# Two-layer graph network with aggregation over a dense adjacency matrix

A Trainium2 kernel in raw Bass, and a series of changes to it. Each change is traced through the code, then its result is given.

The kernel walks over strips of 1024 nodes; for each adjacency group VectorE makes masks and most row sums, TensorE forms ranks and layer-0 sums, and ScalarE turns ranks into codes. Early blocks store their codes in DRAM through `store_codes`, while direct blocks multiply with `support` at once into `part_ps`. The end work of a strip (`x1_sum`, `h1_part`, `support_hi`, `residue`, `support_lo`) is interleaved with the first block of the next strip, or, for the last strip, with the first products of the last phase. A last phase reloads the stored codes, decodes them on ScalarE and VectorE, multiplies them into `o_ps`, copies the sums out with `sums_out`, merges the parts into `agg_ps` and adds `x_all` in `result`. Counting semaphores such as `l1_done`, `o_dve` and `fin_ps` order the engines.

## The inputs

The reference program's inputs, by name, type and shape:

~~~text
x: float32 [8192, 64]
adj: float32 [8192, 8192]
L0_gnn_W: float32 [64, 128]
L1_gnn_weight: float32 [64, 64]
L1_gnn_bias: float32 [64]
~~~

## The kernel

This version passes the check below. Parts that the changes do not touch are left out, as marked.

~~~python
from contextlib import ExitStack
import concourse.bass as bass
from concourse import mybir
ALU = mybir.AluOpType
ACT = mybir.ActivationFunctionType
AX_X = mybir.AxisListType.X
RMAX = bass.bass_isa.ReduceOp.max
F32 = mybir.dt.float32
BF16 = mybir.dt.bfloat16
F16 = mybir.dt.float16
U8 = mybir.dt.uint8
I16 = mybir.dt.int16
P = 128
F = 64
CHUNK = 512
STRIP = 2 * CHUNK
TILES = STRIP // P
GROUP = 4
SLOTS = 4
SUMS_AT = 2
MERGE_AT = 2
RESULT_AT = 1
MAX_NEIGH = 100
EPS = 1e-5
SUPPORT_SCALE = 512.0
LO_SCALE = 2048.0
CODE_UNIT = 128.0
UNSCALE = 2.0 ** (127 - MAX_NEIGH) / SUPPORT_SCALE
PE_SUMS = 2
SQUARES_FROM = 2
DVE_SHARE = 2560
def build_program(nc, x_t, adj_t, w_t, weight, bias, out_t):
    strips, groups = adj_t.shape[0], adj_t.shape[1]
    tiles = groups * GROUP
    blocks = groups // SLOTS
    assert groups % SLOTS == 0 and blocks >= 2 and strips >= 2 and tiles == strips * TILES
    ends = [tiles * e // 64 for e in (64, 56, 48, 32, 16, 0)]
    pieces = [(ends[q + 1], ends[q]) for q in range(5)]
    def direct_blocks(s):
        return min(blocks - 1, s * TILES // (GROUP * SLOTS))
    runs = []
    for s in range(strips):
# ... lines 43 to 51 left out
    BLOCK_TILES = GROUP * SLOTS
    def loop(engine, first, end, body):
        if end - first == 1:
            body(first)
        elif end > first:
            with engine.Fori(first, end) as i:
                body(i)
    codes = nc.dram_tensor("codes", (strips * groups, P, GROUP * STRIP), U8, kind="Internal").ap()
    adj_groups = adj_t.rearrange("s g p c -> (s g) p c")
    with ExitStack() as ctx:
        def sb(name, shape, dt):
            return ctx.enter_context(nc.sbuf_tensor(name, shape, dt))
        def psum(name):
            return ctx.enter_context(nc.psum_tensor(name, [P, CHUNK], F32))
        def sem(name):
            return ctx.enter_context(nc.semaphore(name))
# ... lines 68 to 104 left out
        part_ps = ctx.enter_context(nc.psum_tensor("part", [P, STRIP], F32))
# ... lines 106 to 131 left out
        neigh_ready = sem("neigh_ready")
        deg_ready = sem("deg_ready")
        ht_ps = sem("ht_ps")
        agg_done = sem("agg_done")
        ht_ready = sem("ht_ready")
        lin_done = sem("lin_done")
        h1_ready = sem("h1_ready")
        h1t_ps = sem("h1t_ps")
        h1t_ready = sem("h1t_ready")
        sup_done = sem("sup_done")
        hi_done = sem("hi_done")
        res_ready = sem("res_ready")
        lo_done = sem("lo_done")
        part_ready = sem("part_ready")
        part_done = sem("part_done")
        x1b_ready = sem("x1b_ready")
        var_ready = sem("var_ready")
        std_ready = sem("std_ready")
        own_done = sem("own_done")
        dve_step = sem("dve_step")
        dec_dve = sem("dec_dve")
        dec_act = sem("dec_act")
        l1_done = sem("l1_done")
        o_act = sem("o_act")
        o_dve = sem("o_dve")
        fin_ps = sem("fin_ps")
        y_ready = sem("y_ready")
        feat_o = [neigh_t, deg_part[:, 0:CHUNK]]
        def mask_at(g, k):
            return mask[:, g % 2, k, :]
        LN_STEPS = 9
        def temporaries(count):
            room = support[:].rearrange("p t f -> p (t f)").bitcast(F32)
            return [room[:, q * count * F:(q + 1) * count * F].rearrange("p (t f) -> p t f", f=F) for q in range(2)]
        block = ctx.enter_context(nc.Block())
        @block.sync
        def _(sp):
            def wait(semaphore, count):
                sp.wait_ge(semaphore, count)
                sp.sem_inc(sp_waits, 1)
            for q, (t0, t1) in enumerate(pieces):
                sp.dma_start(x_all[:, t0:t1, :], x_t[:, t0:t1, :]).then_inc(x_in[q], 16)
                if 1 <= q <= SLOTS:
                    sp.dma_start(adj[:, q - 1, :], adj_groups[q - 1]).then_inc(adj_in[q - 1], 16)
            sp.wait_ge(consts, 1)
            for half in range(2):
                rows = slice(half * F, half * F + F)
                sp.dma_start(w1[rows, half, :], w_t[0:F, :]).then_inc(par_in, 16)
                sp.dma_start(w2[rows, half, :], w_t[F:2 * F, :]).then_inc(par_in, 16)
                sp.dma_start(wn[rows, half, :], weight).then_inc(par_in, 16)
            sp.dma_start(bias_bc[:], bias.partition_broadcast(P)).then_inc(par_in, 16)
            def load_block(s, b):
                for g in range(SLOTS):
                    n = s * groups + b * SLOTS + g
                    wait(mask_ready, n - SLOTS + 1)
                    if not isinstance(n, int) or n >= SLOTS + PE_SUMS:
                        wait(deg_added, n - SLOTS + 1 - PE_SUMS)
                    wait(l0_done, n - SLOTS + 1)
                    sp.dma_start(adj[:, g, :], adj_groups[n]).then_inc(adj_in[g], 16)
            load_block(0, 1)
            sp.wait_ge(h_ready, len(pieces))
            sp.dma_start(h_strip[:], h_all[:, 0:TILES, :]).then_inc(hs_in, 16)
            loop(sp, 2, blocks, lambda b: load_block(0, b))
            with sp.Fori(1, strips) as s:
                load_block(s, 0)
                wait(ht_ps, s)
                sp.dma_start(h_strip[:], h_all[:, bass.ds(s * TILES, TILES), :]).then_inc(hs_in, 16)
                loop(sp, 1, blocks, lambda b: load_block(s, b))
            total = strips * groups
# ... lines 201 to 219 left out
            for q in range(SLOTS):
                sp.wait_ge(code_out[q], 16 * stored_total)
            for s0, s1, direct, stored0, _ in runs[1:]:
                stored = blocks - direct
                def codes_of(s):
                    before = (s - s0) * stored + stored0
                    load_codes(s, 0, stored, before, False)
                    loop(sp, 1, stored, lambda b: load_codes(s, b, stored, before, False))
                loop(sp, s0, s1, codes_of)
            last = strips - 1
            sp.wait_ge(y_ready, strips)
            sp.dma_start(out_t[:, last * TILES:, :], t_a[:] if last % 2 == 0 else t_c[:]).then_inc(last_done, 16)
            sp.wait_ge(last_done, 16)
        @block.gpsimd
        def _(pool):
            steps = [0]
            def link(ins):
                steps[0] += 1
                ins.then_inc(pool_chain, 1)
                pool.wait_ge(pool_chain, steps[0])
            def diagonal(t, value, base):
                link(nc.gpsimd.affine_select(out=t, in_=t, compare_op=ALU.not_equal, fill=value, base=base,
                                             pattern=[[-1, t.shape[1]]], channel_multiplier=1))
# ... lines 243 to 266 left out
            for half in range(2):
                pool.wait_ge(out_done[half], 16 * ((strips - half) // 2))
        @block.tensor
        def _(pe):
            def rank(s, b, g, k, first, start):
# ... lines 272 to 275 left out
                for c in range(2):
# ... lines 277 to 283 left out
                    nc.tensor.matmul(rank_ps[c][:], here[:], mask_at(g, k)[:, cols], start=start, stop=True,
                                     skip_group_check=True).then_inc(rank_done, 1)
            def l0(s, b, g, k, first, start, opening_sums):
                n = s * groups + b * SLOTS + g
# ... lines 288 to 292 left out
                for c in range(2):
                    cols = slice(k * STRIP + c * CHUNK, k * STRIP + (c + 1) * CHUNK)
                    if opening_sums and g < PE_SUMS:
                        ins = nc.tensor.matmul(agg_ps[F * c:F * c + F, :], ones[:], adj[:, g, cols],
                                               start=g == 0 and k == 0, stop=True, skip_group_check=True)
                        if g == PE_SUMS - 1 and k == GROUP - 1 and c == 1:
                            ins.then_inc(pe_sums_done, 1)
                    ins = nc.tensor.matmul(l0_ps[F * c:F * c + F, :], h_slot[:, g, GROUP - 1 - k, :],
                                           adj[:, g, cols], start=start, stop=True, skip_group_check=True)
                if k == GROUP - 1:
                    ins.then_inc(l0_done, 1)
            def in_half(t):
                return slice((t % 4) * P, (t % 4 + 1) * P)
            def in_pair(t):
                return slice((t // 2) * P, (t // 2 + 1) * P)
            def transposes(nodes):
                for t in range(0, TILES, 2):
                    ins = nc.tensor.matmul(tr_ps[:, in_pair(t)], nodes[:, t:t + 2, :].rearrange("p t f -> p (t f)"), ident[:],
                                           start=True, stop=True)
                return ins
            def pair_products(out, matrix):
                for t in range(0, TILES, 2):
                    ins = nc.tensor.matmul(out[:, t * F:(t + 2) * F], feat_t[:, in_pair(t)],
                                           matrix[:].rearrange("p a f -> p (a f)"), start=True, stop=True)
                return ins
            def end_products(s):
                pe.wait_ge(hs_in, 16 * s)
                ins = transposes(h_strip)
                ins.then_inc(ht_ps, 1)
                pe.wait_ge(neigh_ready, s)
                for t in range(TILES // 2):
                    both = agg_ps[:].rearrange("p (half t f) -> p half t f", half=2, f=F)[:, :, t, :]
                    ins = nc.tensor.matmul(both, neigh_t[:, in_half(t)], w2[:], start=True, stop=True)
                ins.then_inc(agg_done, 1)
            def end_linear(s):
                pe.wait_ge(deg_ready, s)
# ... lines 329 to 332 left out
                for t in range(TILES):
                    nc.tensor.matmul(deg_ps[:, t:t + 1], deg_part[:, t * P:(t + 1) * P], ones[:, 0:1],
                                     start=True, stop=True, skip_group_check=True)
                    if isinstance(s, int) and s == 1:
                        nc.tensor.matmul(deg_ps[:, t:t + 1], pe_sums[:, in_half(t)], half_ones[:, t // 4:t // 4 + 1],
                                         start=False, stop=True, skip_group_check=True)
                pe.wait_ge(ht_ready, s)
                ins = pair_products(lin_ps, w1)
                ins.then_inc(lin_done, 1)
            def end_h1t(s):
                pe.wait_ge(h1_ready, s)
                ins = transposes(t_c)
                ins.then_inc(h1t_ps, 1)
            def end_support(s):
                pe.wait_ge(h1t_ready, s)
                ins = pair_products(sup_ps, wn)
                ins.then_inc(sup_done, 1)
            def end_partial(s):
                pe.wait_ge(part_ready, s)
                for c in range(2):
                    nc.tensor.matmul(tr_ps[F * c:F * c + F, :], merge[:], partial_t[:, c * CHUNK:(c + 1) * CHUNK],
                                     start=True, stop=True, skip_group_check=True)
                pe.wait_ge(x1b_ready, s)
                for t in range(TILES // 2):
                    both = t_b[:, 2 * t:2 * t + 2, :].rearrange("p t f -> p (t f)")
                    ins = nc.tensor.matmul(tr_ps[:, in_half(t)], both, ident[:], start=False, stop=True, skip_group_check=True)
                ins.then_inc(part_done, 1)
            end_at = {(0, 0): [end_products], (0, 2): [end_linear], (2, 1): [end_h1t], (2, 3): [end_support, end_partial]}
            def clear_direct():
                for c in range(2):
                    nc.tensor.matmul(part_ps[:, c * CHUNK:(c + 1) * CHUNK], zeros[:, 0:P], zeros[:],
                                     start=True, stop=True, skip_group_check=True).then_inc(part_used, 1)
            def l1_direct(s, b, g, k, opening):
                step = 2 * (GROUP * (s * groups + b * SLOTS + g) + k)
                parts = support_of(b * -BLOCK_TILES + (tiles - 1 - g * GROUP - k))
                for c in range(2):
                    cols = slice(c * CHUNK, (c + 1) * CHUNK)
                    if opening and c == 0:
                        pe.wait_ge(part_ready, s)
                    pe.wait_ge(relu_done, step + c + 1)
                    ins = nc.tensor.matmul(part_ps[:, cols], parts, w_direct[:, k % 2, cols],
                                           start=opening, stop=True, skip_group_check=True)
                ins.then_inc(part_used, 1)
            def support_of(tile):
                return support[:, bass.ds(tile, 1), :].rearrange("p a f -> p (a f)")
            def sweep_block(s, b, first, start, direct=False, open_direct=False):
                for g in range(SLOTS):
                    for k in range(GROUP):
                        opening = start and g == 0 and k == 0
                        rank(s, b, g, k, first, opening)
                        l0(s, b, g, k, first, opening, first and start)
                        if direct:
                            l1_direct(s, b, g, k, open_direct and g == 0 and k == 0)
                        if start and not first:
                            for part in end_at.get((g, k), []):
                                part(s)
            pe.wait_ge(consts, 1)
            for s0, s1, direct, _, _ in runs:
                def strip(s):
                    first = s0 == 0
                    sweep_block(s, 0, first, True)
                    loop(pe, 1, blocks - direct, lambda b: sweep_block(s, b, first, False))
                    if direct:
                        pe.wait_ge(lo_done, s)
                        sweep_block(s, blocks - direct, False, False, True, True)
                        loop(pe, blocks - direct + 1, blocks, lambda b: sweep_block(s, b, False, False, True))
                    elif first:
                        clear_direct()
# ... lines 401 to 405 left out
            def product_group(s, b, g, stored, before, start):
# ... lines 407 to 411 left out
                for k in reversed(range(GROUP)):
                    tile = b * BLOCK_TILES + (tiles - stored * BLOCK_TILES + g * GROUP + (GROUP - 1 - k))
                    for c in range(2):
                        ins = nc.tensor.matmul(o_ps[s % 2][c], support_of(tile),
                                               w[:, k * STRIP + c * CHUNK:k * STRIP + (c + 1) * CHUNK],
                                               start=start and g == 0 and k == GROUP - 1, stop=True,
                                               skip_group_check=True)
                ins.then_inc(l1_done, 1)
            def product_block(s, b, stored, before, start):
                if start and s == 1:
                    pe.wait_ge(part_ready, strips)
                elif start:
                    pe.wait_ge(o_act, s - 1)
                    pe.wait_ge(o_dve, s - 1)
                for g in range(SLOTS):
                    product_group(s, b, g, stored, before, start)
                    if start and g == MERGE_AT:
                        merge_parts(s)
            def merge_parts(s):
                pe.wait_ge(o_act, s)
                pe.wait_ge(o_dve, s)
                for c in range(2):
                    ins = nc.tensor.matmul(agg_ps[F * c:F * c + F, :], merge[:], feat_o[c][:], start=True, stop=True)
                ins.then_inc(fin_ps, 1)
            pe.wait_ge(relu_done, 2 * tiles * strips)
            pe.wait_ge(lo_done, strips - 1)
            end_products(strips)
            for m in range(groups):
                if m == groups - TILES // GROUP:
                    pe.wait_ge(lo_done, strips)
                product_group(0, m // SLOTS, m % SLOTS, blocks, 0, m == 0)
                for part in end_late.get(m, []):
                    part(strips)
            for s in range(1, strips):
                product_block(s, 0, stored_in[s], stored_before[s], True)
                loop(pe, 1, stored_in[s], lambda b: product_block(s, b, stored_in[s], stored_before[s], False))
            merge_parts(strips)
        @block.scalar
        def _(act):
            def relu(s, b, g, k):
                n = s * groups + b * SLOTS + g
                step = 2 * (GROUP * n + k)
                for c in range(2):
                    act.wait_ge(rank_done, step + c + 1)
                    nc.scalar.activation(code[:, g, k, c * CHUNK:(c + 1) * CHUNK], rank_ps[c][:], ACT.Relu
                                         ).then_inc(relu_done, 1)
            def relu_direct(s, b, g, k, direct, before):
                step = 2 * (GROUP * (s * groups + b * SLOTS + g) + k)
                nth = (b - (blocks - direct)) * BLOCK_TILES + (g * GROUP + k)
                act.wait_ge(part_used, before * BLOCK_TILES + nth + 1)
                for c in range(2):
                    act.wait_ge(rank_done, step + c + 1)
                    nc.scalar.activation(w_direct[:, k % 2, c * CHUNK:(c + 1) * CHUNK].bitcast(I16), rank_ps[c][:],
                                         ACT.Relu, scale=CODE_UNIT).then_inc(relu_done, 1)
            def store_codes(s, b, g):
                n = s * groups + b * SLOTS + g
                act.wait_ge(relu_done, 2 * GROUP * (n + 1))
                act.dma_start(codes[n], code[:, g].rearrange("p k i -> p (k i)")).then_inc(code_out[g], 16)
            def partial_copy(s, before):
                act.wait_ge(part_used, 2 + before * BLOCK_TILES)
                nc.scalar.activation(partial_t[:], part_ps[:], ACT.Copy).then_inc(part_ready, 1)
            def move_h(s, b, g, first, start):
                n = s * groups + b * SLOTS + g
                if first:
                    tile = tiles - GROUP * (n + 1) if isinstance(n, int) and n < 3 * SLOTS else 0
                    act.wait_ge(h_ready, min(q + 1 for q in range(len(pieces)) if pieces[q][0] <= tile))
                if not (first and start and g < SLOTS):
                    act.wait_ge(l0_done, n - SLOTS + 1)
                wrapped = (tiles - GROUP * g) - b * BLOCK_TILES
                nc.scalar.activation(h_slot[:, g % SLOTS], h_wrap[:, bass.ds(wrapped, GROUP), :], ACT.Copy
                                     ).then_inc(h_moved, 1)
            def neigh_copy(s):
                act.wait_ge(l0_done, s * groups)
                nc.scalar.activation(neigh_t[:], l0_ps[:], ACT.Copy).then_inc(neigh_ready, 1)
            def ht_copy(s):
                act.wait_ge(ht_ps, s)
                nc.scalar.activation(feat_t[:], tr_ps[:], ACT.Relu).then_inc(ht_ready, 1)
            def h1t_copy(s):
                act.wait_ge(h1t_ps, s)
                nc.scalar.activation(feat_t[:], tr_ps[:], ACT.Relu).then_inc(h1t_ready, 1)
            def parts_of(s, part):
                return support[:, bass.ds((s - 1) * TILES, TILES), part * F:(part + 1) * F]
            def std(norm, count):
                act.wait_ge(var_ready, norm)
                nc.scalar.activation(st[:, 4, 0:count], st[:, 3, 0:count], ACT.Sqrt).then_inc(std_ready, 1)
            def x1_std(s):
                std(s + len(pieces), TILES)
            def support_hi(s):
                act.wait_ge(sup_done, s)
                nc.scalar.activation(parts_of(s, 0), sup_ps[:].rearrange("p (t f) -> p t f", f=F), ACT.Copy
                                     ).then_inc(hi_done, 1)
            def support_lo(s):
                act.wait_ge(res_ready, s)
                nc.scalar.activation(parts_of(s, 1), t_a[:], ACT.Copy, scale=LO_SCALE).then_inc(lo_done, 1)
            end_at = {(0, 1): ht_copy, (1, 2): x1_std, (2, 2): h1t_copy, (3, 0): support_hi, (3, 2): support_lo}
            def sweep_block(s, b, first, start, before, stored_before):
                if start and not first:
                    neigh_copy(s)
                for g in range(SLOTS):
                    if not (first and start):
                        act.wait_ge(code_out[g], (stored_before + b) * 16)
                    for k in range(GROUP):
                        relu(s, b, g, k)
                        if k == 2:
                            move_h(s, b, g + 1, first, start)
                        if first and isinstance(b, int) and (b * SLOTS + g, k) in squares_at:
                            piece_squares(squares_at[b * SLOTS + g, k])
                        if first and isinstance(b, int) and (b * SLOTS + g, k) in x_std_at:
                            piece_std(x_std_at[b * SLOTS + g, k])
                        if first and start and g * GROUP + k == PE_SUMS * GROUP:
                            act.wait_ge(pe_sums_done, 1)
                            nc.scalar.activation(pe_sums, agg_ps[:], ACT.Copy, scale=1.0 / F).then_inc(pe_sums_ready, 1)
                        if start and not first:
                            if (g, k) == (1, 1):
                                partial_copy(s, before)
                            if (g, k) in end_at:
                                end_at[g, k](s)
                    store_codes(s, b, g)
            def direct_block(s, b, direct, before):
                for g in range(SLOTS):
                    for k in range(GROUP):
                        relu_direct(s, b, g, k, direct, before)
                        if k == 2:
                            move_h(s, b, g + 1, False, False)
            def piece_squares(q):
                count = pieces[q][1] - pieces[q][0]
                centred, squares = temporaries(count)
                act.wait_ge(dve_step, q * LN_STEPS + 1 - (q - SQUARES_FROM) + 3)
                nc.scalar.activation(squares, centred, ACT.Square).then_inc(squares_ready, 1)
            def piece_std(q):
                std(q + 1, pieces[q][1] - pieces[q][0])
# ... lines 543 to 547 left out
                def strip(s):
                    first = s0 == 0
                    before = (s - s0) * direct + direct0
                    stored_before = (s - s0) * (blocks - direct) + stored0
                    sweep_block(s, 0, first, True, before, stored_before)
                    if first:
                        sweep_block(s, 1, True, False, before, stored_before)
                    loop(act, 2 if first else 1, blocks - direct,
                         lambda b: sweep_block(s, b, first, False, before, stored_before))
                    loop(act, blocks - direct, blocks, lambda b: direct_block(s, b, direct, before))
# ... lines 558 to 560 left out
            end_late = {6: x1_std, 9: h1t_copy, 11: support_hi, 13: support_lo}
            def sums_out(s, done):
                act.wait_ge(l1_done, done)
                if s > 1:
                    act.wait_ge(fin_ps, s - 1)
                nc.scalar.activation(feat_o[0][:], rank_ps[0][:] if s % 2 else part_ps[:, 0:CHUNK], ACT.Copy
                                     ).then_inc(o_act, 1)
            def decode(b, g, before):
                m = (before + b) * SLOTS + g
                act.wait_ge(code_in[g], (before + b + 1) * 16)
                act.wait_ge(l1_done, m - SLOTS + 1)
                cols = slice(DVE_SHARE, GROUP * STRIP)
                nc.scalar.activation(adj[:, g, 2 * STRIP:4 * STRIP].bitcast(I16)[:, cols],
                                     adj[:, g, 0:STRIP].bitcast(U8)[:, cols], ACT.Copy, scale=CODE_UNIT
                                     ).then_inc(dec_act, 1)
# ... lines 576 to 588 left out
            for q in range(SLOTS):
                act.wait_ge(code_out[q], 16 * stored_total)
        @block.vector
        def _(dve):
            def per_tile(col, count=TILES):
                return st[:, col, 0:count].unsqueeze(2).to_broadcast([P, count, F])
            def centre(src, centred, count, done):
                nc.vector.tensor_reduce(st[:, 0, 0:count], src, AX_X, ALU.add).then_inc(dve_step, 1)
                dve.wait_ge(dve_step, done + 1)
                nc.vector.tensor_scalar(st[:, 1, 0:count], st[:, 0, 0:count], 1.0 / F, None, ALU.mult).then_inc(dve_step, 1)
                dve.wait_ge(dve_step, done + 2)
                nc.vector.tensor_tensor(centred, src, per_tile(1, count), ALU.subtract).then_inc(dve_step, 1)
            def variance(squares, count, done):
                nc.vector.tensor_reduce(st[:, 2, 0:count], squares, AX_X, ALU.add).then_inc(dve_step, 1)
                dve.wait_ge(dve_step, done + 5)
                nc.vector.tensor_scalar(st[:, 3, 0:count], st[:, 2, 0:count], 1.0 / F, EPS, ALU.mult, ALU.add
                                        ).then_inc(var_ready, 1)
            def statistics(src, centred, squares, count, done):
                centre(src, centred, count, done)
                dve.wait_ge(dve_step, done + 3)
                nc.vector.tensor_tensor(squares, centred, centred, ALU.mult).then_inc(dve_step, 1)
                dve.wait_ge(dve_step, done + 4)
                variance(squares, count, done)
            def root(count, done, norm):
                dve.wait_ge(std_ready, norm)
                nc.vector.reciprocal(st[:, 5, 0:count], st[:, 4, 0:count]).then_inc(dve_step, 1)
                dve.wait_ge(dve_step, done + 6)
                nc.vector.scalar_tensor_tensor(st[:, 6, 0:count], st[:, 3, 0:count], -0.5, st[:, 5, 0:count],
                                               ALU.mult, ALU.mult).then_inc(dve_step, 1)
                dve.wait_ge(dve_step, done + 7)
                nc.vector.tensor_tensor(st[:, 7, 0:count], st[:, 6, 0:count], st[:, 5, 0:count], ALU.mult
                                        ).then_inc(dve_step, 1)
                dve.wait_ge(dve_step, done + 8)
                nc.vector.scalar_tensor_tensor(st[:, 8, 0:count], st[:, 7, 0:count], 1.5, st[:, 5, 0:count],
                                               ALU.add, ALU.mult).then_inc(dve_step, 1)
                dve.wait_ge(dve_step, done + 9)
            def piece_of(q):
                t0, t1 = pieces[q]
                return slice(t0, t1), t1 - t0, temporaries(t1 - t0), q * LN_STEPS + (1 if q > 0 else 0) - max(q - SQUARES_FROM, 0)
            def piece_statistics(q):
                part, count, tmp, done = piece_of(q)
                dve.wait_ge(x_in[q], 16)
                if q < SQUARES_FROM:
                    statistics(x_all[:, part, :], tmp[0], tmp[1], count, done)
                else:
                    centre(x_all[:, part, :], tmp[0], count, done)
            def piece_variance(q):
                part, count, tmp, done = piece_of(q)
                dve.wait_ge(squares_ready, q - SQUARES_FROM + 1)
                variance(tmp[1], count, done - 1)
            def piece_h(q):
                part, count, tmp, done = piece_of(q)
                root(count, done - (1 if q >= SQUARES_FROM else 0), q + 1)
                nc.vector.scalar_tensor_tensor(h_all[:, part, :], tmp[0], 0.0, per_tile(8, count), ALU.max, ALU.mult
                                               ).then_inc(h_ready, 1)
                if q == 0:
                    dve.wait_ge(h_ready, 1)
                    nc.vector.tensor_copy(h_wrap[:, 0:GROUP, :], h_all[:, tiles - GROUP:, :]).then_inc(dve_step, 1)
            def scale_weight(done):
                dve.wait_ge(par_in, 16 * 7)
                both = wn[:].rearrange("p a f -> p (a f)")
                nc.vector.tensor_reduce(wm[:, 0:1], both, AX_X, ALU.max).then_inc(dve_step, 1)
                nc.vector.tensor_reduce(wm[:, 1:2], both, AX_X, ALU.min).then_inc(dve_step, 1)
                dve.wait_ge(dve_step, done + 2)
                nc.vector.scalar_tensor_tensor(wm[:, 2:3], wm[:, 1:2], -1.0, wm[:, 0:1], ALU.mult, ALU.max
                                               ).then_inc(wmax_part, 1)
                dve.wait_ge(wmax_all, 1)
                nc.vector.tensor_scalar(wm[:, 4:5], wm[:, 3:4], 1e-30, None, ALU.max).then_inc(dve_step, 1)
                dve.wait_ge(dve_step, done + 3)
                nc.vector.reciprocal(wm[:, 5:6], wm[:, 4:5]).then_inc(dve_step, 1)
                dve.wait_ge(dve_step, done + 4)
                nc.vector.tensor_scalar(both, both, wm[:, 5:6], SUPPORT_SCALE, ALU.mult, ALU.mult).then_inc(dve_step, 1)
                nc.vector.tensor_scalar(merge[:], merge[:], wm[:, 4:5], None, ALU.mult).then_inc(dve_step, 1)
            setup_done = len(pieces) * LN_STEPS + 1 - (len(pieces) - SQUARES_FROM) + 6
            END_STEPS = 6 + LN_STEPS
            def masks(s, b, g, first, start):
                n = s * groups + b * SLOTS + g
                dve.wait_ge(adj_in[g], 16 * (s * blocks + b + 1))
                if not (first and start and g < 2):
                    dve.wait_ge(rank_done, 2 * GROUP * (n - 1) + 2)
                nc.vector.tensor_scalar(mask[:, g % 2].rearrange("p k i -> p (k i)"), adj[:, g, :], 0.0, None,
                                        ALU.not_equal).then_inc(mask_ready, 1)
            def row_sums(s, b, g, first, start):
                n = s * groups + b * SLOTS + g
                if start and g == (PE_SUMS if first else 0):
                    if not first:
                        dve.wait_ge(deg_ready, s)
                    nc.vector.tensor_copy(deg_acc[:], adj[:, g, :]).then_inc(deg_added, 1)
                else:
                    dve.wait_ge(deg_added, n - PE_SUMS)
                    nc.vector.tensor_tensor(deg_acc[:], deg_acc[:], adj[:, g, :], ALU.add).then_inc(deg_added, 1)
            def base(s):
                return setup_done + (s - 1) * END_STEPS
            def fold(s):
                dve.wait_ge(deg_added, s * groups - PE_SUMS)
                half = GROUP * STRIP // 2
                nc.vector.tensor_tensor(deg_acc[:, 0:half], deg_acc[:, 0:half], deg_acc[:, half:], ALU.add
                                        ).then_inc(dve_step, 1)
                dve.wait_ge(dve_step, base(s) + 1)
                nc.vector.tensor_tensor(deg_part[:], deg_acc[:, 0:STRIP], deg_acc[:, STRIP:half], ALU.add
                                        ).then_inc(deg_ready, 1)
            def x1_sum(s):
                own = x_all[:, bass.ds((s - 1) * TILES, TILES), :]
                at = base(s)
                dve.wait_ge(lin_done, s)
                nc.vector.tensor_scalar(st[:, 9, 0:TILES], deg_ps[:, 0:TILES], 1.0, None, ALU.add).then_inc(dve_step, 1)
                dve.wait_ge(dve_step, at + 2)
                nc.vector.reciprocal(st[:, 10, 0:TILES], st[:, 9, 0:TILES]).then_inc(dve_step, 1)
                dve.wait_ge(dve_step, at + 3)
                nc.vector.tensor_tensor(t_a[:], agg_ps[:].rearrange("p (t f) -> p t f", f=F), per_tile(10), ALU.mult
                                        ).then_inc(dve_step, 1)
                dve.wait_ge(dve_step, at + 4)
                nc.vector.tensor_tensor(t_b[:], t_a[:], lin_ps.rearrange("p (t f) -> p t f", f=F), ALU.add
                                        ).then_inc(dve_step, 1)
                dve.wait_ge(dve_step, at + 5)
                nc.vector.tensor_tensor(t_a[:], t_b[:], own, ALU.add).then_inc(dve_step, 1)
            def x1_statistics(s):
                dve.wait_ge(dve_step, base(s) + 6)
                statistics(t_a[:], t_b[:], t_c[:], TILES, base(s) + 6)
            def h1_part(s):
                root(TILES, base(s) + 6, s + len(pieces))
                nc.vector.tensor_tensor(t_c[:], t_b[:], per_tile(8), ALU.mult).then_inc(h1_ready, 1)
                dve.wait_ge(h1_ready, s)
                nc.vector.tensor_tensor(t_b[:].rearrange("p (t half) f -> p half t f", half=2),
                                        t_a[:].rearrange("p (half t) f -> p half t f", half=2),
                                        bias_bc[:].unsqueeze(1).unsqueeze(1).to_broadcast([P, 2, TILES // 2, F]), ALU.add
                                        ).then_inc(x1b_ready, 1)
            def residue(s):
                dve.wait_ge(hi_done, s)
                dve.wait_ge(part_done, s)
                dve.wait_ge(x1b_ready, s)
                nc.vector.tensor_tensor(t_a[:], sup_ps[:].rearrange("p (t f) -> p t f", f=F),
                                        support[:, bass.ds((s - 1) * TILES, TILES), 0:F], ALU.subtract
                                        ).then_inc(res_ready, 1)
                nc.vector.tensor_copy(x_all[:, bass.ds((s - 1) * TILES, TILES), :].rearrange("p t f -> p (t f)"), tr_ps[:]
                                      ).then_inc(own_done, 1)
            def sweep_block(s, b, first, start):
                end = start and not first
                for g in range(SLOTS):
                    if end and g == 2:
                        x1_sum(s)
                        x1_statistics(s)
                    masks(s, b, g, first, start)
                    if end and g == 0:
                        fold(s)
                    if end and g == 2:
                        h1_part(s)
                    row_sums(s, b, g, first, start)
                    if end and g == 3:
                        residue(s)
            piece_statistics(0)
# ... lines 740 to 771 left out
            end_late = {3: x1_sum, 5: x1_statistics, 7: h1_part, 12: residue}
            def sums_out(s, done):
                dve.wait_ge(l1_done, done)
                if s > 1:
                    dve.wait_ge(fin_ps, s - 1)
                nc.vector.tensor_copy(feat_o[1], rank_ps[1][:] if s % 2 else part_ps[:, CHUNK:STRIP]).then_inc(o_dve, 1)
            def result(s):
                dve.wait_ge(fin_ps, s)
                if s > 2:
                    dve.wait_ge(out_done[(s - 1) % 2], (s - 1) // 2 * 16)
                nc.vector.tensor_tensor(t_a[:] if s % 2 else t_c[:], agg_ps[:].rearrange("p (t f) -> p t f", f=F),
                                        x_all[:, bass.ds((s - 1) * TILES, TILES), :], ALU.add).then_inc(y_ready, 1)
            def decode(b, g, before, empty):
                m = (before + b) * SLOTS + g
                dve.wait_ge(code_in[g], (before + b + 1) * 16)
                if not empty:
                    dve.wait_ge(l1_done, m - SLOTS + 1)
                cols = slice(0, GROUP * STRIP if empty else DVE_SHARE)
                nc.vector.tensor_scalar(adj[:, g, 2 * STRIP:4 * STRIP].bitcast(I16)[:, cols],
                                        adj[:, g, 0:STRIP].bitcast(U8)[:, cols], CODE_UNIT, None, ALU.mult
                                        ).then_inc(dec_dve, 1)
            for m in range(groups):
                decode(m // SLOTS, m % SLOTS, 0, m < SLOTS)
                if m in end_late:
                    end_late[m](strips)
            dve.wait_ge(own_done, strips)
            for s in range(1, strips):
                before = stored_before[s]
                for g in range(SLOTS):
                    decode(0, g, before, False)
                    if g == RESULT_AT and stored_in[s - 1] == 1 and s > 1:
                        result(s - 1)
                    if g == SUMS_AT:
                        sums_out(s, before * SLOTS)
                if stored_in[s] > 1:
                    for g in range(SLOTS):
                        decode(1, g, before, False)
                        if g == RESULT_AT:
                            result(s)
                    loop(dve, 2, stored_in[s], lambda b: [decode(b, g, before, False) for g in range(SLOTS)])
            if stored_in[strips - 1] == 1:
                result(strips - 1)
            sums_out(strips, stored_total * SLOTS)
            result(strips)
def kernel(x, adj, L0_gnn_W, L1_gnn_weight, L1_gnn_bias):
    import numpy as np
    import concourse.bacc as bacc
    from concourse.bass_utils import run_bass_kernel_spmd
    x, adj = np.asarray(x), np.asarray(adj)
    n = x.shape[0]
    strips, tiles = n // STRIP, n // P
    adj_t = adj.reshape(strips, STRIP, tiles // GROUP, GROUP, P)[:, :, ::-1, ::-1, :]
    arrays = {
        "x_t": np.ascontiguousarray(x.reshape(tiles, P, F).transpose(1, 0, 2)),
        "adj_t": np.ascontiguousarray(adj_t.transpose(0, 2, 4, 3, 1)).reshape(strips, tiles // GROUP, P, GROUP * STRIP),
        "w_t": np.ascontiguousarray(np.asarray(L0_gnn_W).T),
        "weight": np.ascontiguousarray(L1_gnn_weight),
        "bias": np.ascontiguousarray(L1_gnn_bias),
    }
    nc = bacc.Bacc("TRN2", target_bir_lowering=False, num_devices=1)
    args = [nc.dram_tensor(k, a.shape, mybir.dt.from_np(a.dtype), kind="ExternalInput").ap() for k, a in arrays.items()]
    args.append(nc.dram_tensor("out_t", (P, tiles, F), F32, kind="ExternalOutput").ap())
    build_program(nc, *args)
    result = run_bass_kernel_spmd(nc, [arrays], core_ids=[0])
    out = result.results[0]["out_t"].reshape(2, F, strips, CHUNK).transpose(2, 0, 3, 1)
    return np.ascontiguousarray(out).reshape(n, F)
~~~

## The check

Each version is built for the chip and then run in the instruction-level simulator with its race detector on. The run must end, and the outputs must be finite and agree with the reference within bounds. A version can fail by a data race (a PSUM bank conflict among them), a semaphore race, a deadlock, NaN or inf, wrong values, a read of memory that it has not written, or a refusal by the build. The simulator fills memory that was never written with NaN and refuses most reads of bytes that still belong to an earlier tile.

## Change 1, to the kernel above

~~~diff
--- before.py
+++ after.py
@@ -18,7 +18,7 @@
 GROUP = 4
 SLOTS = 4
 SUMS_AT = 2
-MERGE_AT = 2
+MERGE_AT = 3
 RESULT_AT = 1
 MAX_NEIGH = 100
 EPS = 1e-5
@@ -715,11 +715,11 @@
                                         ).then_inc(x1b_ready, 1)
             def residue(s):
                 dve.wait_ge(hi_done, s)
-                dve.wait_ge(part_done, s)
                 dve.wait_ge(x1b_ready, s)
                 nc.vector.tensor_tensor(t_a[:], sup_ps[:].rearrange("p (t f) -> p t f", f=F),
                                         support[:, bass.ds((s - 1) * TILES, TILES), 0:F], ALU.subtract
                                         ).then_inc(res_ready, 1)
+                dve.wait_ge(part_done, s)
                 nc.vector.tensor_copy(x_all[:, bass.ds((s - 1) * TILES, TILES), :].rearrange("p t f -> p (t f)"), tr_ps[:]
                                       ).then_inc(own_done, 1)
             def sweep_block(s, b, first, start):
@@ -809,9 +809,9 @@
                         if g == RESULT_AT:
                             result(s)
                     loop(dve, 2, stored_in[s], lambda b: [decode(b, g, before, False) for g in range(SLOTS)])
+            sums_out(strips, stored_total * SLOTS)
             if stored_in[strips - 1] == 1:
                 result(strips - 1)
-            sums_out(strips, stored_total * SLOTS)
             result(strips)
 def kernel(x, adj, L0_gnn_W, L1_gnn_weight, L1_gnn_bias):
     import numpy as np
~~~

The change merges parts one product group later, moves the `part_done` wait in `residue` below the subtraction, and calls the last `sums_out` before the conditional `result(strips - 1)`. Two things are to be checked: whether `residue` can write `t_a` before `part_done` without disturbing a pending reader, and whether `result(strips - 1)` always reads `agg_ps` before `merge_parts(strips)` overwrites it.

In `residue(s)` the subtraction reads `sup_ps` and the first `F` columns of `support`. `support_hi` raises `hi_done` only after `sup_done`, so both are settled. The last earlier reader of `t_a` is the bias addition in `h1_part`, whose `x1b_ready` is still awaited. `end_partial`, which raises `part_done`, reads `partial_t`, `merge`, `t_b` and `ident` and writes `tr_ps`, never `t_a`. This place holds.

`merge_parts(s)` waits for `o_act` and `o_dve` at `s` and has no wait on `y_ready`. So at `s = strips` `result(s - 1)` is protected only by standing before `sums_out(s)` in VectorE's queue. The assertions give `groups` = 2 * `strips` and `blocks` = `strips` / 2, so `direct_blocks(strips - 1)` is `blocks - 1`, one block is stored, and the conditional `result(strips - 1)` is issued.

It now follows `sums_out(strips, ...)`, which waits only for `l1_done` and `fin_ps` at `strips - 1` and raises `o_dve` to `strips`. TensorE may then write `agg_ps` while `result(strips - 1)` still reads that bank, which the Trainium skill's page "PSUM — Partial Sum Buffer" lists as a collision.

Verdict: it fails with a data race.

Result: the version failed with a data race.

~~~text
PsumBankConflict: PSUM bank conflict (core 0): PE WRITE(agg) and the earlier DVE READ(agg) both use PSUM bank 4, partitions 0-31, and nothing orders them: the earlier instruction is DVE instruction #577 and engine PE is only synchronized with DVE instructions through #576. Two engines may not access one 2048-byte PSUM bank within the same 32-partition quadrant at the same time, reads included and whether or not their bytes overlap (here partitions 0-127 on DVE and 0-63 on PE): the bank is one single-ported RAM per partition and the hardware does not arbitrate. On trn2 the NEFF runs to completion and NRT reports TRAINIUM_NC_ERROR_TYPE_PSUM_COLLISION (NRT_EXEC_COMPLETED_WITH_ERR, code 1004), a colliding read can return corrupted data and a colliding Activation or DVE write is mostly dropped; measured for every pairing of a PE write, an Activation read or write and a DVE read or write in one block, clean across quadrants and across banks. Order the two with a semaphore wait, or put them on different banks. (neuron-cc's scheduler fences such pairs, in a pass concourse does not run; Tile serializes the accesses to each PSUM bank.)
[cut]
~~~

## Change 2, to the kernel above

~~~diff
--- before.py
+++ after.py
@@ -430,8 +430,9 @@
             def merge_parts(s):
                 pe.wait_ge(o_act, s)
                 pe.wait_ge(o_dve, s)
-                for c in range(2):
-                    ins = nc.tensor.matmul(agg_ps[F * c:F * c + F, :], merge[:], feat_o[c][:], start=True, stop=True)
+                for t in range(TILES):
+                    ins = nc.tensor.matmul(agg_ps[:, t * F:(t + 1) * F], feat_o[t // 4][:, (t % 4) * P:(t % 4 + 1) * P],
+                                           merge[:], start=True, stop=True)
                 ins.then_inc(fin_ps, 1)
             pe.wait_ge(relu_done, 2 * tiles * strips)
             pe.wait_ge(lo_done, strips - 1)
~~~

The change replaces the two matmuls of `merge_parts` by eight, which take slices of `feat_o` as the stationary operand and `merge` as the moving one. Two things are to be checked: whether eight `start=True` matmuls into one bank of `agg_ps` keep each other's results, and whether the layout of `agg_ps` matches that of `x_all` in `result` and the host's reshape of `out_t`.

The eight matmuls write `agg_ps[:, t * F:(t + 1) * F]` for `t` from 0 to 7, which are disjoint runs of 64 columns that fill the 512-column bank. Each has `start=True`, and no later matmul accumulates on any of them. The Trainium skill's page "PSUM — Partial Sum Buffer" states that such a start clears status bits of the bank and leaves data alone, so all eight results survive. The waits and the `fin_ps` increment on the last matmul are unchanged.

With a slice of `feat_o` stationary, `agg_ps[p, t * 64 + f]` holds feature `f` of node `t * 128 + p`. `result` adds `x_all`, which `residue` copied from `tr_ps`. There `end_partial` still writes `tr_ps[F * c:F * c + F, :]` with `merge` stationary, so partition `p`, column `q` holds feature `p % 64` of node `512 * (p // 64) + q`. The host's `reshape(2, F, strips, CHUNK)` expects this second layout.

At `p = 1`, `q = 2` the sum therefore adds feature 2 of node 1 to feature 1 of node 2, and the host stores it as the latter. The outputs are wrong.

Verdict: it gives wrong values.

Result: the version gave wrong values.

~~~text
output 0 (8192, 64): relative error 1.412e-01 (under 2e-2 is asked for); farthest at (7897, 33): 5.218213081359863 for 1.165241003036499
~~~

## Change 3, to the kernel above

~~~diff
--- before.py
+++ after.py
@@ -18,8 +18,8 @@
 GROUP = 4
 SLOTS = 4
 SUMS_AT = 2
-MERGE_AT = 2
-RESULT_AT = 1
+MERGE_AT = 3
+RESULT_AT = 0
 MAX_NEIGH = 100
 EPS = 1e-5
 SUPPORT_SCALE = 512.0
@@ -715,11 +715,11 @@
                                         ).then_inc(x1b_ready, 1)
             def residue(s):
                 dve.wait_ge(hi_done, s)
-                dve.wait_ge(part_done, s)
                 dve.wait_ge(x1b_ready, s)
                 nc.vector.tensor_tensor(t_a[:], sup_ps[:].rearrange("p (t f) -> p t f", f=F),
                                         support[:, bass.ds((s - 1) * TILES, TILES), 0:F], ALU.subtract
                                         ).then_inc(res_ready, 1)
+                dve.wait_ge(part_done, s)
                 nc.vector.tensor_copy(x_all[:, bass.ds((s - 1) * TILES, TILES), :].rearrange("p t f -> p (t f)"), tr_ps[:]
                                       ).then_inc(own_done, 1)
             def sweep_block(s, b, first, start):
~~~

The change merges parts one product group later, calls `result` one decode earlier, and moves the `part_done` wait in `residue` below the subtraction. Two things are to be checked: whether `fin_ps` can reach the count that `result` awaits without any decode that follows it, and whether everything the subtraction in `residue` reads or overwrites is settled without `part_done`.

`merge_parts(s)` now follows `product_group` 3 of block 0 and waits for `o_act` and `o_dve` at `s`. On VectorE, `decode(0, 0)` to `decode(0, 3)` and `sums_out(s, ...)`, issued at `g == 2`, all precede `result(s)`, which follows `decode(1, 0)`. TensorE reaches the merge before any product of block 1, so `fin_ps` reaches `s` without `decode(1, 1)`. With one stored block, `result(s - 1)` follows `decode(0, 0)` of the next strip, or the loop when no strip is left, and its four decodes and `sums_out(s - 1, ...)` lie in the previous iteration. In both cases `result` still stands before the next `sums_out`; VectorE's queue is strict FIFO by the Trainium skill's page "TensorE: Matmul & The Clock Gate", so `agg_ps` is read before the next merge.

The subtraction in `residue` reads `sup_ps` and the high half of `support`, both settled by `hi_done`, since `support_hi` waits for `sup_done`. It overwrites `t_a`, whose last reader raised `x1b_ready`. `end_partial` touches neither: it reads `partial_t`, `merge`, `t_b` and `ident` and writes `tr_ps`, and the copy from `tr_ps` still waits for `part_done`. `sup_ps` and `tr_ps` each take 512 fp32 columns, a whole bank, and hold their values side by side, so the subtraction and `end_partial` use different banks. `res_ready` no longer tells ScalarE of `part_done`, but `partial_copy` of the next strip, which overwrites `partial_t`, comes after `relu` waits for `rank_done` counts that TensorE raises after `end_partial`.

Verdict: it passes the check.

Result: the version passed the check.
